# A change to a kernel

A Trainium2 kernel in Tile for eight cores. Each change is traced through the code before it is run; then its result is given, and at the end why.

## The reference

~~~python
import numpy as np
import jax
import jax.numpy as jnp
def _softmax(x, axis=-1):
    return jax.nn.softmax(x, axis=axis)
def _gelu(x):
    return jax.nn.gelu(x, approximate=True)
def _silu(x):
    return jax.nn.silu(x)
def _sigmoid(x):
    return jax.nn.sigmoid(x)
def _layernorm(x, axis=-1, eps=1e-05):
    m = jnp.mean(x, axis=axis, keepdims=True)
    v = jnp.var(x, axis=axis, keepdims=True)
    return (x - m) / jnp.sqrt(v + eps)
def _scatter_add(tgt, idx, src, axis=0):
    return tgt.at[idx].add(src)
def _segment_sum(src, seg, n):
    return jax.ops.segment_sum(src, seg, n)
kernel_name = 'mk_seq_postln_d1_jaxref_r4_151869'
def setup_float32(seed: int=0):
    np.random.seed(seed)
    _w = jnp.asarray
    def _L0_attn_setup():
        import jax, jax.numpy as jnp
        import numpy as np
        D = 512
        HQ = 16
        HKV = 4
        HEAD_DIM = D // HQ
        REP = HQ // HKV
        key = jax.random.key(0)
        kx, kq, kk, kv, ko = jax.random.split(key, 5)
        B, S = (2, 512)
        scale = 1.0 / np.sqrt(D)
        return {'x': jax.random.normal(kx, (B, S, D), dtype=jnp.float32), 'Wq': jax.random.normal(kq, (D, HQ * HEAD_DIM), dtype=jnp.float32) * scale, 'Wk': jax.random.normal(kk, (D, HKV * HEAD_DIM), dtype=jnp.float32) * scale, 'Wv': jax.random.normal(kv, (D, HKV * HEAD_DIM), dtype=jnp.float32) * scale, 'Wo': jax.random.normal(ko, (D, D), dtype=jnp.float32) * scale}
    _L0_attn_in = _L0_attn_setup()
    def _L0_ffn_setup():
        import jax, jax.numpy as jnp
        import numpy as np
        QMAX = 127.0
        QMIN = -128.0
        key = jax.random.key(0)
        k1, k2, k3 = jax.random.split(key, 3)
        B, N, D, O = (4, 1024, 512, 512)
        x = jax.random.normal(k1, (B, N, D), dtype=jnp.float32)
        weight = jax.random.normal(k2, (O, D), dtype=jnp.float32)
        bias = jax.random.normal(k3, (O,), dtype=jnp.float32)
        return {'x': x, 'weight': weight, 'bias': bias}
    _L0_ffn_in = _L0_ffn_setup()
    _d = {'L0_attn_x': _L0_attn_in['x'], 'L0_attn_Wq': _L0_attn_in['Wq'], 'L0_attn_Wk': _L0_attn_in['Wk'], 'L0_attn_Wv': _L0_attn_in['Wv'], 'L0_attn_Wo': _L0_attn_in['Wo'], 'L0_ffn_weight': _L0_ffn_in['weight'], 'L0_ffn_bias': _L0_ffn_in['bias']}
    _x0 = _d['L0_attn_x']
    _d['L0_attn_x'] = jax.random.normal(jax.random.fold_in(jax.random.key(0), 1), (8, 512, 512), dtype=_x0.dtype)
    del _x0
    return _d
def reference_float32(L0_attn_x, L0_attn_Wq, L0_attn_Wk, L0_attn_Wv, L0_attn_Wo, L0_ffn_weight, L0_ffn_bias):
    def _L0_attn_ref(x, Wq, Wk, Wv, Wo):
        import jax, jax.numpy as jnp
        import numpy as np
        D = 512
        HQ = 16
        HKV = 4
        HEAD_DIM = D // HQ
        REP = HQ // HKV
        B, S, _ = x.shape
        q = (x @ Wq).reshape(B, S, HQ, HEAD_DIM).transpose(0, 2, 1, 3)
        k = (x @ Wk).reshape(B, S, HKV, HEAD_DIM).transpose(0, 2, 1, 3)
        v = (x @ Wv).reshape(B, S, HKV, HEAD_DIM).transpose(0, 2, 1, 3)
        k = jnp.repeat(k, REP, axis=1)
        v = jnp.repeat(v, REP, axis=1)
        scores = jnp.einsum('bhqd,bhkd->bhqk', q, k) / jnp.sqrt(jnp.asarray(HEAD_DIM, dtype=x.dtype))
        attn = jax.nn.softmax(scores, axis=-1)
        out = jnp.einsum('bhqk,bhkd->bhqd', attn, v)
        out = out.transpose(0, 2, 1, 3).reshape(B, S, HQ * HEAD_DIM)
        return out @ Wo
    def _L0_ffn_ref(x, weight, bias):
        import jax, jax.numpy as jnp
        import numpy as np
        QMAX = 127.0
        QMIN = -128.0
        w_max = jnp.clip(jnp.max(jnp.abs(weight), axis=1, keepdims=True), 1e-08, None)
        w_scale = w_max / QMAX
        w_q = jnp.clip(jnp.round(weight / w_scale), QMIN, QMAX).astype(jnp.int8)
        w_scale = w_scale.squeeze(1).astype(jnp.float32)
        x_max = jnp.max(jnp.abs(x), axis=2, keepdims=True)
        x_scale = jnp.maximum(x_max / QMAX, 1e-12)
        x_q = jnp.clip(jnp.round(x / x_scale), QMIN, QMAX).astype(jnp.int8)
        acc = jnp.einsum('bnd,od->bno', x_q.astype(jnp.int32), w_q.astype(jnp.int32))
        y = acc.astype(jnp.float32) * x_scale.astype(jnp.float32) * w_scale[None, None, :]
        y = y + bias
        return y.astype(x.dtype)
    x = L0_attn_x
    x = _layernorm(x + _L0_attn_ref(x, L0_attn_Wq, L0_attn_Wk, L0_attn_Wv, L0_attn_Wo), axis=-1)
    x = _layernorm(x + _L0_ffn_ref(x, L0_ffn_weight, L0_ffn_bias), axis=-1)
    return x
_drawn_inputs = setup_float32
def setup_float32(seed=0):
    import zlib
    import numpy as np
    out = dict(_drawn_inputs(seed))
    spreads = {}
    factors = {}
    for name, (base, spread) in spreads.items():
        noise = np.random.default_rng([zlib.crc32(name.encode()), seed]).standard_normal(out[name].shape)
        drawn = base * np.exp(spread * noise) if base else spread * noise
        out[name] = jnp.asarray(drawn.astype(out[name].dtype))
    for name, factor in factors.items():
        out[name] = (out[name] * factor).astype(out[name].dtype)
    return out
def setup_inputs():
    return {k: jnp.asarray(v).astype(jnp.bfloat16) for k, v in setup_float32(0).items()}
def reference(**inputs):
    out = reference_float32(**{k: v.astype(jnp.float32) for k, v in inputs.items()})
    return jax.tree.map(lambda v: v.astype(jnp.bfloat16), out)
~~~

## The kernel

This version passes the check below.

~~~python
import concourse.bass as bass
from concourse import mybir
from concourse.masks import make_identity
from concourse.libnrt import PhysicalAddress, get_dma_mask_from_physical, logical_to_physical_core_id
BF = mybir.dt.bfloat16
F16 = mybir.dt.float16
F32 = mybir.dt.float32
ALU = mybir.AluOpType
ACTF = mybir.ActivationFunctionType
AX = mybir.AxisListType
POOL = mybir.EngineType.Pool
SP = mybir.EngineType.SP
S = 512
D = 512
P = 128
G = 4
T = 4
HD = 32
NCH = 4
MAGIC = 1536.0
SCALE = 1.0 / (32.0 ** 0.5)
def input_shard_spec():
    return {"L0_attn_x": (("core_a", "core_b", "hbm"), None, None)}
def kernel(tc, ins, outs):
    nc = tc.nc
    x = ins["L0_attn_x"]
    wq, wk, wv, wo = (ins["L0_attn_W" + n] for n in "qkvo")
    wf, bias = ins["L0_ffn_weight"], ins["L0_ffn_bias"]
    out = outs[0]
    with (
        tc.sbuf_pool(name="const", bufs=1) as cp,
        tc.sbuf_pool(name="work", bufs=2) as wp,
        tc.sbuf_pool(name="pp", bufs=2) as ppool,
        tc.psum_pool(name="scps", bufs=2) as scp,
        tc.psum_pool(name="ops", bufs=2) as op_,
        tc.psum_pool(name="mmps", bufs=2) as mp,
    ):
        x_sb = cp.tile([P, NCH, D], BF, name="x_sb")
        wq_sb = cp.tile([P, 4, G, T, HD], BF, name="wq_sb")
        wk_sb = cp.tile([P, 4, P], BF, name="wk_sb")
        wv_sb = cp.tile([P, 4, P], BF, name="wv_sb")
        wo_sb = cp.tile([P, 4, D], BF, name="wo_sb")
        wf_sb = cp.tile([P, 4, D], BF, name="wf_sb")
        bias_sb = cp.tile([P, D], BF, name="bias_sb")
        xr = x[0].rearrange("(c p) d -> p c d", p=P)
        wqr = wq.rearrange("(c p) n -> p c n", p=P)
        for c in range(NCH):
            nc.sync.dma_start(out=x_sb[:, c, :], in_=xr[:, c, :])
        for h in range(2):
            nc.scalar.dma_start(
                out=wq_sb[:, 2 * h:2 * h + 2].rearrange("p c g t d -> p c (g t d)"),
                in_=wqr[:, 2 * h:2 * h + 2, :],
            )
        nc.scalar.dma_start(out=wk_sb[:], in_=wk.rearrange("(c p) n -> p c n", p=P))
        nc.sync.dma_start(out=wv_sb[:], in_=wv.rearrange("(c p) n -> p c n", p=P))
        nc.sync.dma_start(
            out=bias_sb[:], in_=bias.rearrange("(o n) -> o n", o=1).broadcast_to([P, D])
        )
        nc.sync.dma_start(out=wf_sb[:], in_=wf.rearrange("(c p) n -> p c n", p=P))
        nc.sync.dma_start(out=wo_sb[:], in_=wo.rearrange("(c p) n -> p c n", p=P))
        zer = cp.tile([P, D], BF, name="zer")
        nc.vector.memset(zer[:], 0.0)
        ident = cp.tile([P, P], BF, name="ident")
        make_identity(nc, ident[:])
        ident16 = cp.tile([P, P], F16, name="ident16")
        nc.vector.tensor_copy(ident16[:], ident[:])
        va = cp.tile([P, 4, G, HD + 1], BF, name="va")
        nc.gpsimd.memset(va[:], 1.0)
        mhalf = cp.tile([P, 1], F32, name="mhalf")
        nc.vector.memset(mhalf[:], -0.5)
        tbl = cp.tile([P, 1], F32, name="tbl")
        nc.scalar.activation(tbl[:], zer[:, 0:1], ACTF.Exp)
        wps = mp.tile([P, D], F32, name="wps", tag="mm")
        for i in range(8):
            nc.tensor.matmul(wps[:], zer[:, 0:P], zer[:], start=True, stop=True)
        xT = cp.tile([P, 4, S], BF, name="xT")
        def x_transpose(c):
            tp = scp.tile([P, 4, P], BF, name="tp", tag="sc")
            for dc in range(4):
                nc.tensor.transpose(tp[:, dc, :], x_sb[:, c, dc * P:(dc + 1) * P], ident[:])
            nc.vector.tensor_copy(xT[:, 0:2, c * P:(c + 1) * P], tp[:, 0:2])
            nc.scalar.copy(xT[:, 2:4, c * P:(c + 1) * P], tp[:, 2:4])
        kT = cp.tile([P, S], BF, name="kT")
        def make_k(h):
            kps = op_.tile([P, 256], F32, name="kps", tag="ops")
            sl = slice(h * 256, (h + 1) * 256)
            for dc in range(4):
                nc.tensor.matmul(kps[:], wk_sb[:, dc, :], xT[:, dc, sl], start=dc == 0, stop=dc == 3)
            (nc.scalar.copy if h == 0 else nc.vector.tensor_copy)(kT[:, sl], kps[:])
        wqp = cp.tile([P, 4, T, G, HD], BF, name="wqp")
        q = cp.tile([P, NCH, T, P], BF, name="q")
        def make_q(c):
            qps = mp.tile([P, T, P], F32, name="qps", tag="mm")
            for t in range(T):
                for dc in range(4):
                    nc.tensor.matmul(
                        qps[:, t, :],
                        wqp[:, dc, t].rearrange("p g d -> p (g d)"),
                        xT[:, dc, c * P:(c + 1) * P],
                        start=dc == 0,
                        stop=dc == 3,
                    )
            nc.vector.tensor_copy(q[:, c], qps[:])
        def make_v():
            vps = mp.tile([P, 4, P], F32, name="vps", tag="mm")
            for tt in range(4):
                for dc in range(4):
                    nc.tensor.matmul(
                        vps[:, tt, :],
                        xT[:, dc, tt * P:(tt + 1) * P],
                        wv_sb[:, dc, :],
                        start=dc == 0,
                        stop=dc == 3,
                    )
            nc.vector.tensor_copy(
                va[:, :, :, 0:HD], vps[:].rearrange("p k (g d) -> p k g d", g=G)
            )
        x_transpose(0)
        for dc in range(4):
            nc.vector.tensor_copy(wqp[:, dc], wq_sb[:, dc].rearrange("p g t d -> p t g d"))
        x_transpose(1)
        make_q(0)
        make_k(0)
        x_transpose(2)
        x_transpose(3)
        make_k(1)
        wT = cp.tile([P, 4, D], BF, name="wT")
        def prep_w():
            wmx = cp.tile([P, 4], F32, name="wmx")
            wsc = cp.tile([P, 4], F32, name="wsc")
            wiv = cp.tile([P, 4], F32, name="wiv")
            for oc in range(4):
                nc.vector.tensor_reduce(
                    wmx[:, oc:oc + 1], wf_sb[:, oc, :], axis=AX.X, op=ALU.max, apply_absolute_value=True
                )
            nc.vector.tensor_scalar(wsc[:], wmx[:], 1e-8, 1.0 / 127.0, op0=ALU.max, op1=ALU.mult)
            nc.vector.reciprocal(wiv[:], wsc[:])
            for oc in range(4):
                t1 = wp.tile([P, D], F16, name="wt1")
                nc.gpsimd.tensor_scalar(
                    t1[:], wf_sb[:, oc, :], wiv[:, oc:oc + 1], MAGIC, op0=ALU.mult, op1=ALU.add
                )
                t2 = wp.tile([P, D], BF, name="wt2")
                nc.gpsimd.tensor_scalar(
                    t2[:], t1[:], -MAGIC, wsc[:, oc:oc + 1], op0=ALU.add, op1=ALU.mult
                )
                tp = mp.tile([P, 4, P], BF, name="wtp", tag="mm")
                for dc in range(4):
                    nc.tensor.transpose(tp[:, dc, :], t2[:, dc * P:(dc + 1) * P], ident[:])
                nc.vector.tensor_copy(wT[:, :, oc * P:(oc + 1) * P], tp[:])
        every = cp.tile([P, NCH, 8, D], BF, name="every")
        fin = [cp.tile([P, D], BF, name=f"fin{c}") for c in range(NCH)]
        def attn(c):
            pt = ppool.tile([P, 2, 4, 2, T, P], BF, name="pt")
            o_sb = wp.tile([P, 2, 8, HD], BF, name="o_sb")
            for i in range(2):
                ops = op_.tile([P, 8, HD + 1], F32, name="ops", tag="ops")
                for kt in range(4):
                    sc = scp.tile([P, 2, 512], F32, name="sc", tag="sc")
                    for j in range(2):
                        gs = slice((2 * i + j) * HD, (2 * i + j + 1) * HD)
                        nc.tensor.matmul(
                            sc[:, j, :],
                            kT[gs, kt * P:(kt + 1) * P],
                            q[gs, c].rearrange("p t q -> p (t q)"),
                            start=True,
                            stop=True,
                        )
                    nc.scalar.activation(
                        pt[:, i, kt].rearrange("p j t q -> p j (t q)"),
                        sc[:],
                        ACTF.Exp,
                        scale=SCALE,
                    )
                if c == 0 and i == 0:
                    make_v()
                for j in range(2):
                    for t in range(T):
                        for kt in range(4):
                            nc.tensor.matmul(
                                ops[:, j * T + t, :],
                                pt[:, i, kt, j, t, :],
                                va[:, kt, 2 * i + j, :],
                                start=kt == 0,
                                stop=kt == 3,
                            )
                ri = wp.tile([P, 8, 1], F32, name=f"ri{i}")
                nc.vector.reciprocal(ri[:], ops[:, :, HD:HD + 1])
                nc.vector.tensor_tensor(
                    o_sb[:, i], ops[:, :, 0:HD], ri[:].broadcast_to([P, 8, HD]), op=ALU.mult
                )
            return o_sb
        def rstd_of(mv, nm):
            ve = wp.tile([P, 1], F32, name=nm + "ve")
            nc.vector.tensor_scalar_add(ve[:], mv[:, 1:2], 1e-5)
            rs = wp.tile([P, 1], F32, name=nm + "rs")
            nc.gpsimd.tensor_tensor(rs[:], ve[:], mhalf[:], op=ALU.pow)
            return rs
        def post(c, o_sb, last):
            otp = mp.tile([P, 4, P], BF, name="otp", tag="mm")
            of = o_sb[:].rearrange("p b h d -> p (b h d)")
            for fc in range(4):
                nc.tensor.transpose(otp[:, fc, :], of[:, fc * P:(fc + 1) * P], ident[:])
            oT = wp.tile([P, 4, P], BF, name="oT")
            nc.vector.tensor_copy(oT[:], otp[:])
            aps = mp.tile([P, D], F32, name="aps", tag="mm")
            nc.tensor.matmul(aps[:], ident[:], x_sb[:, c, :], start=True, stop=False)
            for fc in range(4):
                nc.tensor.matmul(aps[:], oT[:, fc, :], wo_sb[:, fc, :], start=False, stop=fc == 3)
            st = wp.tile([P, 6], F32, name="st")
            nc.vector.bn_stats(st[:], aps[:])
            mv = wp.tile([P, 2], F32, name="mv")
            nc.vector.bn_aggr(mv[:], st[:])
            rs = rstd_of(mv, "a")
            x1 = wp.tile([P, D], F32, name="x1")
            nc.vector.tensor_scalar(
                x1[:], aps[:], mv[:, 0:1], rs[:], op0=ALU.subtract, op1=ALU.mult
            )
            am = wp.tile([P, 1], F32, name="am")
            nc.vector.tensor_reduce(am[:], x1[:], axis=AX.X, op=ALU.max, apply_absolute_value=True)
            xs = wp.tile([P, 1], F32, name="xs")
            nc.vector.tensor_scalar(xs[:], am[:], 1.0 / 127.0, 1e-12, op0=ALU.mult, op1=ALU.max)
            xi = wp.tile([P, 1], F32, name="xi")
            nc.vector.reciprocal(xi[:], xs[:])
            xq = wp.tile([P, D], F16, name="xq")
            (nc.vector if last else nc.gpsimd).tensor_scalar(
                xq[:], x1[:], xi[:], MAGIC, op0=ALU.mult, op1=ALU.add
            )
            x1b = wp.tile([P, D], F32, name="x1b")
            nc.gpsimd.tensor_tensor(x1b[:], x1[:], bias_sb[:], op=ALU.add)
            qtp = mp.tile([P, 4, P], F16, name="qtp", tag="mm")
            for dc in range(4):
                nc.tensor.transpose(qtp[:, dc, :], xq[:, dc * P:(dc + 1) * P], ident16[:])
            xqT = wp.tile([P, 4, P], BF, name="xqT")
            nc.vector.tensor_scalar(xqT[:], qtp[:], -MAGIC, 127.0, op0=ALU.add, op1=ALU.min)
            fps = mp.tile([P, D], F32, name="fps", tag="mm")
            for dc in range(4):
                nc.tensor.matmul(fps[:], xqT[:, dc, :], wT[:, dc, :], start=dc == 0, stop=dc == 3)
            z = wp.tile([P, D], F32, name="z")
            nc.vector.scalar_tensor_tensor(
                z[:], fps[:], xs[:], x1b[:], op0=ALU.mult, op1=ALU.add
            )
            st2 = wp.tile([P, 6], F32, name="st2")
            nc.vector.bn_stats(st2[:], z[:])
            mv2 = wp.tile([P, 2], F32, name="mv2")
            nc.vector.bn_aggr(mv2[:], st2[:])
            rs2 = rstd_of(mv2, "b")
            (nc.vector if last else nc.gpsimd).tensor_scalar(
                fin[c][:], z[:], mv2[:, 0:1], rs2[:], op0=ALU.subtract, op1=ALU.mult
            )
        o = {}
        o[0] = attn(0)
        for c in range(1, NCH):
            make_q(c)
        prep_w()
        for c in range(NCH):
            if c + 1 < NCH:
                o[c + 1] = attn(c + 1)
            post(c, o[c], c == NCH - 1)
        outr = out.rearrange("b (c p) d -> p b c d", p=P)
        with tc.collective(
            replica_groups=[list(range(8))], shared_outs=[every[:]], sems=NCH
        ) as cc:
            cc.wait_entry_barrier(synchronizes=[every[:]])
            for c in range(NCH):
                for arm in tc.SwitchCoreId([POOL, SP], n=128):
                    me = arm.logical % 8
                    base = arm.logical - me
                    if me != 0:
                        dst = logical_to_physical_core_id(base, arm.node_id_4)
                        dpa = PhysicalAddress.from_phys(dst)
                        mask = get_dma_mask_from_physical(arm.pa.phys, dst)
                        cc.remote_dma(
                            every[:, c, me, :],
                            fin[c][:],
                            remote_sem=cc.sems[c],
                            pid=dpa.pnc,
                            routing_id=dpa.rid,
                            dma_engine_mask=mask,
                        )
                    else:
                        tot = 0
                        for r in range(1, 8):
                            src = logical_to_physical_core_id(base + r, arm.node_id_4)
                            tot += bin(get_dma_mask_from_physical(src, arm.pa.phys)).count("1")
                        cc.wait_inc(cc.sems[c], tot, acquire=[every[:, c]])
                        nc.sync.dma_start(out=outr[:, 0, c, :], in_=fin[c][:])
                        nc.sync.dma_start(out=outr[:, 1:8, c, :], in_=every[:, c, 1:8, :])
~~~

## The check

Each version is built for the chip and then run in the instruction-level simulator with its race detector on. The run must end, and the outputs must be finite and agree with the reference within bounds. A version can fail by a data race, a semaphore race, a deadlock, NaN or inf, wrong values, a read of memory that it has not written, or a refusal by the build. The simulator fills memory that was never written with NaN and refuses most reads of bytes that still belong to an earlier tile. Tile gives a tile its slot at its first write; tiles of one tag take their slots in the order in which the code first writes them, while other ready work may be reordered; a deadlock over slots is found when the kernel is built.

## Change 1, to the kernel above

~~~diff
--- before.py
+++ after.py
@@ -31,9 +31,7 @@
         tc.sbuf_pool(name="const", bufs=1) as cp,
         tc.sbuf_pool(name="work", bufs=2) as wp,
         tc.sbuf_pool(name="pp", bufs=2) as ppool,
-        tc.psum_pool(name="scps", bufs=2) as scp,
-        tc.psum_pool(name="ops", bufs=2) as op_,
-        tc.psum_pool(name="mmps", bufs=2) as mp,
+        tc.psum_pool(name="ps", bufs=1) as psp,
     ):
         x_sb = cp.tile([P, NCH, D], BF, name="x_sb")
         wq_sb = cp.tile([P, 4, G, T, HD], BF, name="wq_sb")
@@ -42,221 +40,330 @@
         wo_sb = cp.tile([P, 4, D], BF, name="wo_sb")
         wf_sb = cp.tile([P, 4, D], BF, name="wf_sb")
         bias_sb = cp.tile([P, D], BF, name="bias_sb")
-        xr = x[0].rearrange("(c p) d -> p c d", p=P)
-        wqr = wq.rearrange("(c p) n -> p c n", p=P)
-        for c in range(NCH):
-            nc.sync.dma_start(out=x_sb[:, c, :], in_=xr[:, c, :])
-        for h in range(2):
-            nc.scalar.dma_start(
-                out=wq_sb[:, 2 * h:2 * h + 2].rearrange("p c g t d -> p c (g t d)"),
-                in_=wqr[:, 2 * h:2 * h + 2, :],
-            )
-        nc.scalar.dma_start(out=wk_sb[:], in_=wk.rearrange("(c p) n -> p c n", p=P))
-        nc.sync.dma_start(out=wv_sb[:], in_=wv.rearrange("(c p) n -> p c n", p=P))
-        nc.sync.dma_start(
-            out=bias_sb[:], in_=bias.rearrange("(o n) -> o n", o=1).broadcast_to([P, D])
-        )
-        nc.sync.dma_start(out=wf_sb[:], in_=wf.rearrange("(c p) n -> p c n", p=P))
-        nc.sync.dma_start(out=wo_sb[:], in_=wo.rearrange("(c p) n -> p c n", p=P))
         zer = cp.tile([P, D], BF, name="zer")
-        nc.vector.memset(zer[:], 0.0)
+        mhalf = cp.tile([P, 1], F32, name="mhalf")
+        tbl = cp.tile([P, 1], F32, name="tbl")
         ident = cp.tile([P, P], BF, name="ident")
-        make_identity(nc, ident[:])
         ident16 = cp.tile([P, P], F16, name="ident16")
-        nc.vector.tensor_copy(ident16[:], ident[:])
         va = cp.tile([P, 4, G, HD + 1], BF, name="va")
-        nc.gpsimd.memset(va[:], 1.0)
-        mhalf = cp.tile([P, 1], F32, name="mhalf")
-        nc.vector.memset(mhalf[:], -0.5)
-        tbl = cp.tile([P, 1], F32, name="tbl")
-        nc.scalar.activation(tbl[:], zer[:, 0:1], ACTF.Exp)
-        wps = mp.tile([P, D], F32, name="wps", tag="mm")
-        for i in range(8):
-            nc.tensor.matmul(wps[:], zer[:, 0:P], zer[:], start=True, stop=True)
         xT = cp.tile([P, 4, S], BF, name="xT")
-        def x_transpose(c):
-            tp = scp.tile([P, 4, P], BF, name="tp", tag="sc")
-            for dc in range(4):
-                nc.tensor.transpose(tp[:, dc, :], x_sb[:, c, dc * P:(dc + 1) * P], ident[:])
-            nc.vector.tensor_copy(xT[:, 0:2, c * P:(c + 1) * P], tp[:, 0:2])
-            nc.scalar.copy(xT[:, 2:4, c * P:(c + 1) * P], tp[:, 2:4])
         kT = cp.tile([P, S], BF, name="kT")
-        def make_k(h):
-            kps = op_.tile([P, 256], F32, name="kps", tag="ops")
+        kX = cp.tile([P, S], BF, name="kX")
+        wqp = cp.tile([P, 4, T, G, HD], BF, name="wqp")
+        qs = [cp.tile([P, T, P], BF, name=f"q{c}") for c in range(NCH)]
+        qx = [cp.tile([P, T, P], BF, name=f"qx{c}") for c in range(NCH)]
+        wT = cp.tile([P, 4, D], BF, name="wT")
+        every = cp.tile([P, NCH, 8, D], BF, name="every")
+        fin = [cp.tile([P, D], BF, name=f"fin{c}") for c in range(NCH)]
+        V, A, PE, GP = nc.vector, nc.scalar, nc.tensor, nc.gpsimd
+        ring = [0]
+        def ring_tile(shape, dt, name):
+            t = psp.tile(shape, dt, name=name, tag=f"s{ring[0] % 3}")
+            ring[0] += 1
+            return t
+        def loads():
+            xr = x[0].rearrange("(c p) d -> p c d", p=P)
+            wqr = wq.rearrange("(c p) n -> p c n", p=P)
+            for c in range(NCH):
+                nc.sync.dma_start(out=x_sb[:, c, :], in_=xr[:, c, :])
+            for h in range(2):
+                A.dma_start(
+                    out=wq_sb[:, 2 * h:2 * h + 2].rearrange("p c g t d -> p c (g t d)"),
+                    in_=wqr[:, 2 * h:2 * h + 2, :],
+                )
+            A.dma_start(out=wk_sb[:], in_=wk.rearrange("(c p) n -> p c n", p=P))
+            nc.sync.dma_start(out=wv_sb[:], in_=wv.rearrange("(c p) n -> p c n", p=P))
+            nc.sync.dma_start(out=wf_sb[:], in_=wf.rearrange("(c p) n -> p c n", p=P))
+            nc.sync.dma_start(out=wo_sb[:], in_=wo.rearrange("(c p) n -> p c n", p=P))
+            nc.sync.dma_start(
+                out=bias_sb[:], in_=bias.rearrange("(o n) -> o n", o=1).broadcast_to([P, D])
+            )
+        def x_transpose(c, tag):
+            tp = psp.tile([P, 4, P], BF, name="tp", tag=tag)
+            for dc in range(4):
+                PE.transpose(tp[:, dc, :], x_sb[:, c, dc * P:(dc + 1) * P], ident[:])
+            sl = slice(c * P, (c + 1) * P)
+            A.copy(xT[:, 2:4, sl], tp[:, 2:4])
+            V.tensor_copy(xT[:, 0:2, sl], tp[:, 0:2])
+        def k_mm(ps, h):
             sl = slice(h * 256, (h + 1) * 256)
             for dc in range(4):
-                nc.tensor.matmul(kps[:], wk_sb[:, dc, :], xT[:, dc, sl], start=dc == 0, stop=dc == 3)
-            (nc.scalar.copy if h == 0 else nc.vector.tensor_copy)(kT[:, sl], kps[:])
-        wqp = cp.tile([P, 4, T, G, HD], BF, name="wqp")
-        q = cp.tile([P, NCH, T, P], BF, name="q")
-        def make_q(c):
-            qps = mp.tile([P, T, P], F32, name="qps", tag="mm")
-            for t in range(T):
+                PE.matmul(ps, wk_sb[:, dc, :], xT[:, dc, sl], start=dc == 0, stop=dc == 3)
+        def q_mm(ps, c, ts=range(T)):
+            for t in ts:
                 for dc in range(4):
-                    nc.tensor.matmul(
-                        qps[:, t, :],
+                    PE.matmul(
+                        ps[:, t * P:(t + 1) * P],
                         wqp[:, dc, t].rearrange("p g d -> p (g d)"),
                         xT[:, dc, c * P:(c + 1) * P],
                         start=dc == 0,
                         stop=dc == 3,
                     )
-            nc.vector.tensor_copy(q[:, c], qps[:])
-        def make_v():
-            vps = mp.tile([P, 4, P], F32, name="vps", tag="mm")
+        def q_ev(ps, c):
+            V.tensor_copy(qs[c][:].rearrange("p t q -> p (t q)"), ps)
+        def swap(dst, src):
+            nc.sync.dma_start(out=dst[0:64], in_=src[64:128])
+            nc.sync.dma_start(out=dst[64:128], in_=src[0:64])
+        def v_mm(ps):
             for tt in range(4):
                 for dc in range(4):
-                    nc.tensor.matmul(
-                        vps[:, tt, :],
+                    PE.matmul(
+                        ps[:, tt * P:(tt + 1) * P],
                         xT[:, dc, tt * P:(tt + 1) * P],
                         wv_sb[:, dc, :],
                         start=dc == 0,
                         stop=dc == 3,
                     )
-            nc.vector.tensor_copy(
-                va[:, :, :, 0:HD], vps[:].rearrange("p k (g d) -> p k g d", g=G)
-            )
-        x_transpose(0)
-        for dc in range(4):
-            nc.vector.tensor_copy(wqp[:, dc], wq_sb[:, dc].rearrange("p g t d -> p t g d"))
-        x_transpose(1)
-        make_q(0)
-        make_k(0)
-        x_transpose(2)
-        x_transpose(3)
-        make_k(1)
-        wT = cp.tile([P, 4, D], BF, name="wT")
-        def prep_w():
-            wmx = cp.tile([P, 4], F32, name="wmx")
-            wsc = cp.tile([P, 4], F32, name="wsc")
-            wiv = cp.tile([P, 4], F32, name="wiv")
-            for oc in range(4):
-                nc.vector.tensor_reduce(
-                    wmx[:, oc:oc + 1], wf_sb[:, oc, :], axis=AX.X, op=ALU.max, apply_absolute_value=True
-                )
-            nc.vector.tensor_scalar(wsc[:], wmx[:], 1e-8, 1.0 / 127.0, op0=ALU.max, op1=ALU.mult)
-            nc.vector.reciprocal(wiv[:], wsc[:])
+        wmx = cp.tile([P, 4], F32, name="wmx")
+        wsc = cp.tile([P, 4], F32, name="wsc")
+        wiv = cp.tile([P, 4], F32, name="wiv")
+        wt2 = [None] * 4
+        def w_max(oc):
+            V.tensor_reduce(
+                wmx[:, oc:oc + 1], wf_sb[:, oc, :], axis=AX.X, op=ALU.max, apply_absolute_value=True
+            )
+        def w_quant():
+            V.tensor_scalar(wsc[:], wmx[:], 1e-8, 1.0 / 127.0, op0=ALU.max, op1=ALU.mult)
+            V.reciprocal(wiv[:], wsc[:])
             for oc in range(4):
                 t1 = wp.tile([P, D], F16, name="wt1")
-                nc.gpsimd.tensor_scalar(
+                GP.tensor_scalar(
                     t1[:], wf_sb[:, oc, :], wiv[:, oc:oc + 1], MAGIC, op0=ALU.mult, op1=ALU.add
                 )
-                t2 = wp.tile([P, D], BF, name="wt2")
-                nc.gpsimd.tensor_scalar(
-                    t2[:], t1[:], -MAGIC, wsc[:, oc:oc + 1], op0=ALU.add, op1=ALU.mult
-                )
-                tp = mp.tile([P, 4, P], BF, name="wtp", tag="mm")
-                for dc in range(4):
-                    nc.tensor.transpose(tp[:, dc, :], t2[:, dc * P:(dc + 1) * P], ident[:])
-                nc.vector.tensor_copy(wT[:, :, oc * P:(oc + 1) * P], tp[:])
-        every = cp.tile([P, NCH, 8, D], BF, name="every")
-        fin = [cp.tile([P, D], BF, name=f"fin{c}") for c in range(NCH)]
-        def attn(c):
-            pt = ppool.tile([P, 2, 4, 2, T, P], BF, name="pt")
-            o_sb = wp.tile([P, 2, 8, HD], BF, name="o_sb")
-            for i in range(2):
-                ops = op_.tile([P, 8, HD + 1], F32, name="ops", tag="ops")
-                for kt in range(4):
-                    sc = scp.tile([P, 2, 512], F32, name="sc", tag="sc")
-                    for j in range(2):
-                        gs = slice((2 * i + j) * HD, (2 * i + j + 1) * HD)
-                        nc.tensor.matmul(
-                            sc[:, j, :],
-                            kT[gs, kt * P:(kt + 1) * P],
-                            q[gs, c].rearrange("p t q -> p (t q)"),
-                            start=True,
-                            stop=True,
-                        )
-                    nc.scalar.activation(
-                        pt[:, i, kt].rearrange("p j t q -> p j (t q)"),
-                        sc[:],
-                        ACTF.Exp,
-                        scale=SCALE,
+                wt2[oc] = cp.tile([P, D], BF, name=f"wt2{oc}")
+                GP.tensor_scalar(
+                    wt2[oc][:], t1[:], -MAGIC, wsc[:, oc:oc + 1], op0=ALU.add, op1=ALU.mult
+                )
+        def w_tr(oc, tag):
+            tp = psp.tile([P, 4, P], BF, name="wtp", tag=tag)
+            for dc in range(4):
+                PE.transpose(tp[:, dc, :], wt2[oc][:, dc * P:(dc + 1) * P], ident[:])
+            V.tensor_copy(wT[:, :, oc * P:(oc + 1) * P], tp[:])
+        pts = {}
+        def pt_of(n):
+            c, i, kt = n // 8, n % 8 // 4, n % 4
+            if n % 4 == 0:
+                pts[c, i] = ppool.tile([P, 4, 2, T, P], BF, name=f"pt{i}")
+            return pts[c, i][:, kt]
+        def scores(n, k=1):
+            tiles = [ring_tile([P, 2, 512], F32, "sc") for _ in range(k)]
+            for j in range(2):
+                for e in range(k):
+                    c, i, kt = (n + e) // 8, (n + e) % 8 // 4, (n + e) % 4
+                    if e == 0:
+                        kk, qq, st = kT, qs[c], 2 * i + j
+                    else:
+                        kk, qq, st = kX, qx[c], (2 * i + j + 2) % 4
+                    gs = slice(st * HD, (st + 1) * HD)
+                    PE.matmul(
+                        tiles[e][:, j, :],
+                        kk[gs, kt * P:(kt + 1) * P],
+                        qq[gs].rearrange("p t q -> p (t q)"),
+                        start=True,
+                        stop=True,
                     )
-                if c == 0 and i == 0:
-                    make_v()
-                for j in range(2):
-                    for t in range(T):
-                        for kt in range(4):
-                            nc.tensor.matmul(
-                                ops[:, j * T + t, :],
-                                pt[:, i, kt, j, t, :],
-                                va[:, kt, 2 * i + j, :],
-                                start=kt == 0,
-                                stop=kt == 3,
-                            )
+            for e in range(k):
+                A.activation(
+                    pt_of(n + e).rearrange("p j t q -> p j (t q)"), tiles[e][:], ACTF.Exp, scale=SCALE
+                )
+        osb, opst = {}, {}
+        def pv(n):
+            c, i, kt = n // 8, n % 8 // 4, n % 4
+            if kt == 0:
+                opst[c, i] = psp.tile([P, 8, HD + 1], F32, name="ops", tag="ops")
+            ops = opst[c, i]
+            for j in range(2):
+                for t in range(T):
+                    PE.matmul(
+                        ops[:, j * T + t, :],
+                        pts[c, i][:, kt, j, t, :],
+                        va[:, kt, 2 * i + j, :],
+                        start=kt == 0 and j == 0 and t == 0,
+                        stop=kt == 3,
+                        skip_group_check=True,
+                    )
+            if kt == 3:
+                if i == 0:
+                    osb[c] = wp.tile([P, 2, 8, HD], BF, name="o_sb")
                 ri = wp.tile([P, 8, 1], F32, name=f"ri{i}")
-                nc.vector.reciprocal(ri[:], ops[:, :, HD:HD + 1])
-                nc.vector.tensor_tensor(
-                    o_sb[:, i], ops[:, :, 0:HD], ri[:].broadcast_to([P, 8, HD]), op=ALU.mult
-                )
-            return o_sb
+                V.reciprocal(ri[:], ops[:, :, HD:HD + 1])
+                V.tensor_tensor(
+                    osb[c][:, i], ops[:, :, 0:HD], ri[:].broadcast_to([P, 8, HD]), op=ALU.mult
+                )
         def rstd_of(mv, nm):
             ve = wp.tile([P, 1], F32, name=nm + "ve")
-            nc.vector.tensor_scalar_add(ve[:], mv[:, 1:2], 1e-5)
+            V.tensor_scalar_add(ve[:], mv[:, 1:2], 1e-5)
             rs = wp.tile([P, 1], F32, name=nm + "rs")
-            nc.gpsimd.tensor_tensor(rs[:], ve[:], mhalf[:], op=ALU.pow)
+            GP.tensor_tensor(rs[:], ve[:], mhalf[:], op=ALU.pow)
             return rs
-        def post(c, o_sb, last):
-            otp = mp.tile([P, 4, P], BF, name="otp", tag="mm")
-            of = o_sb[:].rearrange("p b h d -> p (b h d)")
+        R = {}
+        def post_a(c, tag="mm"):
+            otp = psp.tile([P, 4, P], BF, name="otp", tag=tag)
+            of = osb[c][:].rearrange("p b h d -> p (b h d)")
             for fc in range(4):
-                nc.tensor.transpose(otp[:, fc, :], of[:, fc * P:(fc + 1) * P], ident[:])
+                PE.transpose(otp[:, fc, :], of[:, fc * P:(fc + 1) * P], ident[:])
             oT = wp.tile([P, 4, P], BF, name="oT")
-            nc.vector.tensor_copy(oT[:], otp[:])
-            aps = mp.tile([P, D], F32, name="aps", tag="mm")
-            nc.tensor.matmul(aps[:], ident[:], x_sb[:, c, :], start=True, stop=False)
+            V.tensor_copy(oT[:], otp[:])
+            R[c, "oT"] = oT
+        def post_b1(c, tag="mm"):
+            aps = psp.tile([P, D], F32, name="aps", tag=tag)
             for fc in range(4):
-                nc.tensor.matmul(aps[:], oT[:, fc, :], wo_sb[:, fc, :], start=False, stop=fc == 3)
+                PE.matmul(aps[:], R[c, "oT"][:, fc, :], wo_sb[:, fc, :], start=fc == 0, stop=fc == 3)
+            y = wp.tile([P, D], F32, name="y")
+            V.tensor_tensor(y[:], aps[:], x_sb[:, c, :], op=ALU.add)
             st = wp.tile([P, 6], F32, name="st")
-            nc.vector.bn_stats(st[:], aps[:])
+            V.bn_stats(st[:], y[:])
             mv = wp.tile([P, 2], F32, name="mv")
-            nc.vector.bn_aggr(mv[:], st[:])
-            rs = rstd_of(mv, "a")
+            V.bn_aggr(mv[:], st[:])
+            R[c, "b"] = y, mv, rstd_of(mv, "a")
+        def post_b2(c, last):
+            y, mv, rs = R[c, "b"]
             x1 = wp.tile([P, D], F32, name="x1")
-            nc.vector.tensor_scalar(
-                x1[:], aps[:], mv[:, 0:1], rs[:], op0=ALU.subtract, op1=ALU.mult
-            )
+            V.tensor_scalar(x1[:], y[:], mv[:, 0:1], rs[:], op0=ALU.subtract, op1=ALU.mult)
             am = wp.tile([P, 1], F32, name="am")
-            nc.vector.tensor_reduce(am[:], x1[:], axis=AX.X, op=ALU.max, apply_absolute_value=True)
+            V.tensor_reduce(am[:], x1[:], axis=AX.X, op=ALU.max, apply_absolute_value=True)
             xs = wp.tile([P, 1], F32, name="xs")
-            nc.vector.tensor_scalar(xs[:], am[:], 1.0 / 127.0, 1e-12, op0=ALU.mult, op1=ALU.max)
+            V.tensor_scalar(xs[:], am[:], 1.0 / 127.0, 1e-12, op0=ALU.mult, op1=ALU.max)
             xi = wp.tile([P, 1], F32, name="xi")
-            nc.vector.reciprocal(xi[:], xs[:])
+            V.reciprocal(xi[:], xs[:])
             xq = wp.tile([P, D], F16, name="xq")
-            (nc.vector if last else nc.gpsimd).tensor_scalar(
+            (V if last else GP).tensor_scalar(
                 xq[:], x1[:], xi[:], MAGIC, op0=ALU.mult, op1=ALU.add
             )
             x1b = wp.tile([P, D], F32, name="x1b")
-            nc.gpsimd.tensor_tensor(x1b[:], x1[:], bias_sb[:], op=ALU.add)
-            qtp = mp.tile([P, 4, P], F16, name="qtp", tag="mm")
-            for dc in range(4):
-                nc.tensor.transpose(qtp[:, dc, :], xq[:, dc * P:(dc + 1) * P], ident16[:])
+            GP.tensor_tensor(x1b[:], x1[:], bias_sb[:], op=ALU.add)
+            R[c, "c"] = xq, xs, x1b
+        def post_c(c, tag="mm"):
+            xq, xs, x1b = R[c, "c"]
+            qtp = psp.tile([P, 4, P], F16, name="qtp", tag=tag)
+            for dc in range(4):
+                PE.transpose(qtp[:, dc, :], xq[:, dc * P:(dc + 1) * P], ident16[:])
             xqT = wp.tile([P, 4, P], BF, name="xqT")
-            nc.vector.tensor_scalar(xqT[:], qtp[:], -MAGIC, 127.0, op0=ALU.add, op1=ALU.min)
-            fps = mp.tile([P, D], F32, name="fps", tag="mm")
-            for dc in range(4):
-                nc.tensor.matmul(fps[:], xqT[:, dc, :], wT[:, dc, :], start=dc == 0, stop=dc == 3)
+            V.tensor_scalar(xqT[:], qtp[:], -MAGIC, 127.0, op0=ALU.add, op1=ALU.min)
+            R[c, "xqT"] = xqT
+        def post_d1(c, tag="mm"):
+            xq, xs, x1b = R[c, "c"]
+            xqT = R[c, "xqT"]
+            fps = psp.tile([P, D], F32, name="fps", tag=tag)
+            for dc in range(4):
+                PE.matmul(fps[:], xqT[:, dc, :], wT[:, dc, :], start=dc == 0, stop=dc == 3)
             z = wp.tile([P, D], F32, name="z")
-            nc.vector.scalar_tensor_tensor(
-                z[:], fps[:], xs[:], x1b[:], op0=ALU.mult, op1=ALU.add
-            )
+            V.scalar_tensor_tensor(z[:], fps[:], xs[:], x1b[:], op0=ALU.mult, op1=ALU.add)
+            R[c, "z"] = z
+        def post_d2(c, last):
+            z = R[c, "z"]
             st2 = wp.tile([P, 6], F32, name="st2")
-            nc.vector.bn_stats(st2[:], z[:])
+            V.bn_stats(st2[:], z[:])
             mv2 = wp.tile([P, 2], F32, name="mv2")
-            nc.vector.bn_aggr(mv2[:], st2[:])
+            V.bn_aggr(mv2[:], st2[:])
             rs2 = rstd_of(mv2, "b")
-            (nc.vector if last else nc.gpsimd).tensor_scalar(
+            (V if last else GP).tensor_scalar(
                 fin[c][:], z[:], mv2[:, 0:1], rs2[:], op0=ALU.subtract, op1=ALU.mult
             )
-        o = {}
-        o[0] = attn(0)
-        for c in range(1, NCH):
-            make_q(c)
-        prep_w()
-        for c in range(NCH):
-            if c + 1 < NCH:
-                o[c + 1] = attn(c + 1)
-            post(c, o[c], c == NCH - 1)
+        V.memset(zer[:], 0.0)
+        V.memset(mhalf[:], -0.5)
+        make_identity(nc, ident[:])
+        GP.tensor_copy(ident16[:], ident[:])
+        GP.memset(va[:], 1.0)
+        with tc.manual_schedule(
+            engines={mybir.EngineType.PE, mybir.EngineType.Activation, mybir.EngineType.DVE}
+        ):
+            loads()
+            A.activation(tbl[:], zer[:, 0:1], ACTF.Exp)
+            wps = psp.tile([P, D], F32, name="wps", tag="s2")
+            for i in range(5):
+                PE.matmul(wps[:], zer[:, 0:P], zer[:], start=True, stop=True)
+            x_transpose(0, "mm")
+            for dc in range(2):
+                V.tensor_copy(wqp[:, dc], wq_sb[:, dc].rearrange("p g t d -> p t g d"))
+            x_transpose(1, "ops")
+            for dc in range(2, 4):
+                V.tensor_copy(wqp[:, dc], wq_sb[:, dc].rearrange("p g t d -> p t g d"))
+            qk = ring_tile([P, 2, 512], F32, "qk")
+            q_mm(qk[:, 0], 0)
+            V.tensor_copy(qs[0][:, 0:2].rearrange("p t q -> p (t q)"), qk[:, 0, 0:256])
+            x_transpose(2, "mm")
+            k_mm(qk[:, 1, 0:256], 0)
+            A.copy(qs[0][:, 2:4].rearrange("p t q -> p (t q)"), qk[:, 0, 256:512])
+            V.tensor_copy(kT[:, 0:256], qk[:, 1, 0:256])
+            x_transpose(3, "ops")
+            scores(0)
+            k1 = psp.tile([P, 256], F32, name="k1", tag="mm")
+            k_mm(k1[:], 1)
+            V.tensor_copy(kT[:, 256:512], k1[:])
+            swap(kX, kT)
+            scores(1)
+            xa = ring_tile([P, 2, 512], F32, "xa")
+            v_mm(xa[:, 1])
+            V.tensor_copy(
+                va[:, :, :, 0:HD], xa[:, 1].rearrange("p (k g d) -> p k g d", g=G, d=HD)
+            )
+            scores(2)
+            q_mm(xa[:, 0], 1)
+            q_ev(xa[:, 0], 1)
+            swap(qx[1], qs[1])
+            pv(0)
+            scores(3)
+            pv(1)
+            xb = ring_tile([P, 2, 512], F32, "xb")
+            q_mm(xb[:, 0], 2, (0, 1))
+            w_max(0)
+            scores(4)
+            pv(2)
+            q_mm(xb[:, 0], 2, (2, 3))
+            q_ev(xb[:, 0], 2)
+            swap(qx[2], qs[2])
+            scores(5)
+            pv(3)
+            q_mm(xb[:, 1], 3, (0, 1))
+            w_max(1)
+            w_max(2)
+            ring[0] += 1
+            scores(6)
+            pv(4)
+            q_mm(xb[:, 1], 3, (2, 3))
+            q_ev(xb[:, 1], 3)
+            swap(qx[3], qs[3])
+            scores(7)
+            pv(5)
+            w_max(3)
+            w_quant()
+            for c in range(1, NCH):
+                for m in range(4):
+                    n = 8 * c + 2 * m
+                    if c == 1 and m == 0:
+                        scores(n, 2)
+                        pv(n - 2)
+                    if n + 2 < 8 * NCH:
+                        scores(n + 2, 2)
+                    pv(n - 1)
+                    if c == 1:
+                        w_tr(m, "mm")
+                    if m == 1:
+                        if c >= 2:
+                            post_c(c - 2)
+                        post_a(c - 1)
+                    elif m == 2:
+                        post_b1(c - 1)
+                    elif m == 3:
+                        if c >= 2:
+                            post_d1(c - 2)
+                        post_b2(c - 1, False)
+                        if c >= 2:
+                            post_d2(c - 2, False)
+                    pv(n)
+            n = NCH * 8 - 1
+            pv(n)
+            L = NCH - 1
+            post_a(L, "s0")
+            post_c(L - 1, "s2")
+            post_b1(L, "s1")
+            post_d1(L - 1, "s2")
+            post_b2(L, True)
+            post_d2(L - 1, False)
+            post_c(L, "s0")
+            post_d1(L, "s1")
+            post_d2(L, True)
         outr = out.rearrange("b (c p) d -> p b c d", p=P)
         with tc.collective(
             replica_groups=[list(range(8))], shared_outs=[every[:]], sems=NCH
~~~

### Trace

1. The diff, hunk by hunk.
- Pools: three PSUM pools become `psp` with `bufs=1` and tags `s0`, `s1`, `s2`, `mm`, `ops`.
- Tiles: `q` is split into `qs[c]`; `kX`, `qx[c]`, per-`oc` `wt2` and `y` are new; `pt` is split by `i`.
- Helpers: `ring_tile` rotates the s tags; `scores` may issue two score tiles; `swap` adds SBUF-to-SBUF DMAs.
- `pv` accumulates per kt with one `start` per ops tile and `skip_group_check`.
- `post` is cut into six pieces, and the residual moves from an identity matmul to a vector add into `y`.
- Emission is software-pipelined inside `tc.manual_schedule` for PE, Activation and DVE. The collective is untouched.

2. PSUM space. An s tile is at most `[P, 2, 512]` F32, which is 4096 bytes or two banks, so three tags take 6 banks. `mm` is at most `[P, D]` F32, one bank. `ops` is 8·33·4 = 1056 bytes, one bank. The sum is 8 banks, exactly what the Trainium skill's PSUM page gives per partition. Each matmul output lies in one bank, since `tiles[e][:, j, :]` is 512 F32.

3. Ring slots: does any s tile get overwritten, or wait on an access traced later?
- qk takes index 0 (s0), scores(0) s1, scores(1) s2, xa s0, scores(2) s1, scores(3) s2, xb s0, scores(4) s1, scores(5) s2.
- `ring[0] += 1` moves 9 to 10, because s0 still holds xb. So scores(6) is s1, scores(7) s2, and scores(8, 2) takes s0 and s1.
- qk's last readers, the `A.copy` to `qs[0]` and the copy to `kT[:, 0:256]`, are before xa. xa's last is `q_ev(xa[:, 0], 1)`, before xb's first write. xb's last is `q_ev(xb[:, 1], 3)`, before scores(8, 2).
- Later, tile n has index n+4: 29 is s0, 30 is s1, 31 is s2. The tail's `post_a(L, "s0")`, `post_c(L - 1, "s2")` and `post_b1(L, "s1")` follow their exps.
Without the skip, scores(6) would have asked for s0 while xb's later writes stood behind it in PE order. The skip removes that cycle.

4. Tags `mm` and `ops` with one slot. On `mm` the order is transposes 0 and 2, k1, `w_tr`, then the post pieces. Each tile's evacuation (for example `V.tensor_copy(oT[:], otp[:])`) is emitted before the next tile's first write. On `ops`, transposes 1 and 3 are evacuated before pv(0). Each kt==3 emits the reciprocal and multiply before the next kt==0. With three engines held in code order and every dependency pointing back, no slot cycle forms. GpSimd and SP are left free, but their inputs also come from earlier code.

5. pv indices: is any n skipped or early? The prologue runs 0 to 5. At c=1, m=0 (n=8), scores(8, 2), pv(6), scores(10, 2), pv(7), pv(8) follow. At n=10 come scores(12, 2), pv(9), pv(10). At c=2, m=0 (n=16): scores(18, 2), pv(15), pv(16). At n=28 scores(30, 2) is issued; at n=30 the guard `n + 2 < 8 * NCH` stops it, pv(29) and pv(30) run, and pv(31) follows the loop. Every n occurs once, in order, after its exp.

6. Accumulation in ops. `start=kt == 0 and j == 0 and t == 0` is true for one matmul of 32 columns-groups' worth of work. Do the other seven column blocks start from stale sums? The PSUM page states that a first matmul clears the bits of the whole 2 KiB bank over its quadrants. Output covers all 128 partitions, so the other blocks at kt=0 find clear bits and overwrite; kt=1 to 3 add. Interleaved matmuls target other banks, so none clears these bits. The start must come first; `engines={mybir.EngineType.PE, ...}` keeps PE order, and the TensorE page says matmuls complete in program order. The "32 columns-groups" wording above is wrong: there are 8 blocks of 33 columns over 4 trips of kt, 32 matmuls in all, one with start. The mechanism stands.

7. Split groups in xb. `q_mm(xb[:, 0], 2, (0, 1))` and later `(2, 3)` share a bank. Each t runs dc 0 to 3 without interruption in that bank, so the later start clears only bits of finished groups and leaves data. `q_ev` reads after both.

8. Swapped copies: do the heads match? `kX[0:64]` takes `kT[64:128]` and the reverse, so row group s of kX holds group (s+2)%4. With e=1, st = (2i+j+2)%4, so the data is group 2i+j. For i=1, j=1, st=1 holds group 3. `qx[c]` is swapped alike. Pairs begin at n=8, so `qx[0]` is never read. Writers come first: `swap(kX, kT)` after both kT halves, `swap(qx[c], qs[c])` after each `q_ev`. These are plain SBUF DMAs on sync with disjoint destinations.

9. Row tiles and banks. A pair issues e=0 at row st and e=1 two strips away, possibly concurrent. The TensorE write rule forbids different row tiles of one tiling mode in one bank and quadrant at the same time. `tiles[0][:, j]` and `tiles[1][:, j]` are in separate two-bank tiles, and j=0 and j=1 are separate banks, so four banks serve four matmuls.

10. ACT against DVE on one bank. `A.copy(... qk[:, 0, 256:512])` and the V copy of `qk[:, 0, 0:256]` both read bank 0, and in `x_transpose` both read tp. Reads of one bank by two engines collide on the chip, but both are accesses of one tile, where tile tracking serializes same-bank pairs. V's read while `k_mm` writes `qk[:, 1, 0:256]` is another bank.

11. Early data. scores(0) needs kT columns 0:128, `qs[0]` halves written by V and A: all emitted before. scores(2) reads columns 256:384, after `k1` was copied. pv(0) reads va after both the memset and the V copy. `q_mm(xb[:, 1], 3)` needs transpose 3, done.

12. Work-pool lifetimes with two slots. xq, xs and x1b of chunk k are written at c=k+1, m=3. They are read at c=k+2 in `post_c` and `post_d1`, before chunk k+2 is written. osb[c] is allocated at pv(8c+3); post_a(c) runs after pv(8c+9), before osb[c+1] even begins. pt0 for c=2 is written by scores(16), long after pv(3). post_d1(0) at c=2, m=3 needs all of wT, which the four `w_tr` calls at c=1 complete. `w_quant` follows all four `w_max`.

13. Arithmetic of the post stage. `aps` starts at fc==0, and `y = aps + x_sb` equals the removed identity matmul in F32. The new add has one PSUM and one SBUF input. The GpSimd operands are all SBUF, `GP.tensor_copy(ident16[:], ident[:])` included. Chunks 0 to 2 reach `fin` through GpSimd and chunk 3 through VectorE, before the unchanged collective. SBUF growth is small.

14. Weighing. No fault was followed to a failure. The riskiest new access is the single-start accumulation in `ops`, closed by `start=kt == 0 and j == 0 and t == 0` with PE in code order. Second is the one-slot ring, closed by `ring[0] += 1`. The interface of `manual_schedule` is not printed, which leaves some doubt. The forecast is a pass.

Verdict before the run: it passes the check (chance of passing: 84 in 100).

### Result

The version passed the check.

## Why change 1 passed

A near version gave wrong values:

~~~text
AssertionError: relative error 3.964850e-02 > 2e-2
assert 0.03964850327228633 < 0.02
~~~

From that version to this one:

~~~diff
--- before.py
+++ after.py
@@ -179,5 +179,5 @@
                         pts[c, i][:, kt, j, t, :],
                         va[:, kt, 2 * i + j, :],
-                        start=kt == 0,
+                        start=kt == 0 and j == 0 and t == 0,
                         stop=kt == 3,
                         skip_group_check=True,
~~~

It could most easily have broken in the `ops` accumulators. `pv` now visits the eight column blocks once per `kt`, so eight groups stay open together in one bank (8·33·4 = 1056 bytes).

The deciding rule comes from the Trainium skill's PSUM page: a start matmul clears the written-bits, not the data, of the whole 2 KiB bank over the quadrants it writes. A later non-start matmul overwrites where the bit is clear.

`start=kt == 0 and j == 0 and t == 0` gives one start per tile. At `kt` 0 the other seven blocks find clear bits and overwrite; `kt` 1 to 3 add. The schedule holding PE in code order keeps that start first.

With `start=kt == 0`, eight starts hit the bank. The last, `j` 1 and `t` 3, clears the other seven blocks' bits, so at `kt` 1 they overwrite their first partial sum. The ones column of `va` loses the same 128 keys, so those heads become averages over 384 of 512 keys: finite and mildly wrong, consistent with `relative error 3.964850e-02 > 2e-2`. `skip_group_check=True` stands in both versions.

The earlier kernel used `start=kt == 0` safely because `kt` was innermost: each block finished before the next start.

On a chip. No chip run of this version is shown, and a pass in the simulator leaves that open.

The trace in hindsight. The forecast was right, and step 6 decided it: one start clears the bank, and seven blocks then overwrite.

Step 6 first wrote "32 columns-groups' worth of work" and corrected itself: 8 blocks of 33 columns, 32 matmuls, one start.

Step 4 is false in "`w_tr`, then the post pieces": at `c` 1, `post_a(0)` falls between `w_tr(1)` and `w_tr(2)`, and `post_b1(0)` between `w_tr(2)` and `w_tr(3)`. Each is still evacuated before the next write.

Step 12 is false for chunk 2 in "read at c=k+2": its `post_c` and `post_d1` run in the tail. It is false for chunk 3 as well: its `post_b2` writes `xq`, `xs` and `x1b` in the tail, not at "c=k+1, m=3". They are read there too, and its `post_a` follows pv(31), since there is no pv(33). The slots still hold, because each read comes before the slot's next writer.

Steps 4, 6 and 14 rested on the unprinted `manual_schedule`; the pass settles in the simulator that it builds and ends.

To carry over. When a loop reorder leaves several accumulation groups open in one PSUM bank and quadrant, count the start matmuls per bank: only the first issued there may start, and the groups must use disjoint columns.
